# A change to a kernel

A Trainium2 kernel in raw Bass. Each change is traced through the code before it is run; then its result is given, and at the end why.

## The inputs

From the reference program:

~~~python
kernel_name = 'mk_adj_resnorm_d1_adj_64_a9d521'
_drawn_inputs = setup_inputs
def setup_inputs(seed: int = 0):
    np.random.seed(seed)
    _w = jnp.asarray
    def _rec_inputs():
        import jax
        import jax.numpy as jnp
        _gk = jax.random.key(seed)
        x = -9.806e-05 + 1 * jax.random.normal(jax.random.fold_in(_gk, 1), (8192, 64), jnp.float32)
        _a = jax.random.bernoulli(jax.random.fold_in(_gk, 2), 0.000976562, (8192, 8192))
        adj = _a.astype(jnp.int32)
        return x, adj
    x, adj = _rec_inputs()
    def _L0_gnn_setup():
        import jax, jax.numpy as jnp
        import numpy as np
        ALPHA = 0.2
        NEG_BIG = -9000000000000000.0
        key = jax.random.key(seed)
        k1, k2, k3, k4, k5 = jax.random.split(key, 5)
        N, M, F_in, F_out = (8192, 8192, 64, 64)
        item_embs = jax.random.normal(k1, (N, F_in), dtype=jnp.float32)
        entity_embs = jax.random.normal(k2, (M, F_in), dtype=jnp.float32)
        adj = jax.random.randint(k3, (N, M), 0, 2, dtype=jnp.int32)
        W = jax.random.normal(k4, (F_in, F_out), dtype=jnp.float32)
        a = jax.random.normal(k5, (2 * F_out, 1), dtype=jnp.float32)
        return {'item_embs': item_embs, 'entity_embs': entity_embs, 'adj': adj, 'W': W, 'a': a}
    _L0_gnn_all = _L0_gnn_setup()
    _L0_gnn_in = {k: v for k, v in _L0_gnn_all.items() if k in ('entity_embs', 'W', 'a', )}
    del _L0_gnn_all
    return {
        "x": x,
        "adj": adj,
        "L0_gnn_entity_embs": _L0_gnn_in["entity_embs"],
        "L0_gnn_W": _L0_gnn_in["W"],
        "L0_gnn_a": _L0_gnn_in["a"],
    }
def setup_inputs(seed=0):
    import zlib
    import numpy as np
    out = dict(_drawn_inputs(seed))
    spreads = {}
    factors = {}
    for name, (base, spread) in spreads.items():
        noise = np.random.default_rng([zlib.crc32(name.encode()), seed]).standard_normal(out[name].shape)
        drawn = base * np.exp(spread * noise) if base else spread * noise
        out[name] = jnp.asarray(drawn.astype(out[name].dtype))
    for name, factor in factors.items():
        out[name] = (out[name] * factor).astype(out[name].dtype)
    return out
~~~

## The kernel

This version passes the check below.

~~~python
import concourse.bass as bass
from concourse import mybir
from contextlib import ExitStack
def gat_resnorm_kernel(
    nc: bass.Bass,
    x: bass.AP,
    adj: bass.AP,
    ent: bass.AP,
    w: bass.AP,
    a: bass.AP,
    out: bass.AP,
):
    fp32 = mybir.dt.float32
    bf16 = mybir.dt.bfloat16
    ALU = mybir.AluOpType
    ACT = mybir.ActivationFunctionType
    AX = mybir.AxisListType
    P = 128
    N, F = x.shape
    M = ent.shape[0]
    SB = 512
    NB = SB // P
    NS = N // SB
    NT = M // P
    NC = 4
    QC = M // NC
    CT = QC // P
    LH = 2
    LB = NB // LH
    HC = QC // LH
    SLOTS = 6
    TURN = 3
    NQ = NC * NB
    G = 32
    ALPHA = 0.2
    LIFT = 2.0 ** 40
    UNIT = 2.0 ** -43
    NEAR = 2.0 ** -40
    EPS = 1e-5
    RING = 16
    GT = 4
    NG = NT // GT
    NH = NT // 2
    PAIRS = 14
    SINGLES = NT - 2 * PAIRS
    BANKS = 3
    assert SINGLES % BANKS == 0
    units = []
    for n in range(PAIRS):
        units.append((len(units) and units[-1][0] + units[-1][1], 2))
        for _ in range((n + 1) * SINGLES // PAIRS - n * SINGLES // PAIRS):
            units.append((units[-1][0] + units[-1][1], 1))
    NU = len(units)
    AHEAD = 2
    HOLD = 4
    def first_of(k):
        return units[k][0]
    def end_of(k):
        return units[k][0] + units[k][1]
    def is_pair(k):
        return units[k][1] == 2
    def nth_pair(k):
        return sum(is_pair(m) for m in range(k))
    def nth_single(k):
        return k - nth_pair(k)
    def pieces_by(k):
        done, budget = 0, 0
        for m in range(min(k, NU + 4)):
            for _ in range(2):
                if done < 3 * NG and m >= HOLD:
                    tiles = done // 3 * GT + (2, 4, 4)[done % 3]
                    if m >= NU + 1 or tiles <= (end_of(m - 1) if m <= NU else NT):
                        done += 1
        return done
    x_rows = x.rearrange("(p n) f -> p n f", p=P)
    out_rows = out.rearrange("(p n) f -> p n f", p=P)
    adj_rows = adj.rearrange("(p n) m -> p n m", p=P)
    ent_tiles = ent.rearrange("(t p) f -> p t f", p=P)
    ctx = ExitStack()
    with ctx:
        def sb(name, shape, dt):
            return ctx.enter_context(nc.sbuf_tensor(name, shape, dt))
        def pb(name, shape, dt):
            return ctx.enter_context(nc.psum_tensor(name, shape, dt))
        def sem(name):
            return ctx.enter_context(nc.semaphore(name))
        marks = [sb(f"marks{i}", [P, NB, QC], bf16) for i in range(SLOTS)]
        v_bcast = sb("v_bcast", [P, M], bf16)
        ent_sb = sb("ent_sb", [P, NT, F], fp32)
        probs = sb("probs", [P, RING, SB], fp32)
        w8_bcast = sb("w8_bcast", [P, TURN, SB], fp32)
        w8_diag = sb("w8_diag", [P, SB], fp32)
        shift_diag = sb("shift_diag", [P, TURN, NB, P], bf16)
        hsum = sb("hsum", [P, SB], fp32)
        den_sb = sb("den_sb", [P, SB], fp32)
        x_all = sb("x_all", [P, N // P, F], fp32)
        y_a = sb("y_a", [P, NB, F], fp32)
        y_b = sb("y_b", [P, NB, F], fp32)
        y_c = sb("y_c", [P, NB, F], fp32)
        ident_f = sb("ident_f", [P, P], fp32)
        ident_b = sb("ident_b", [P, P], bf16)
        per_g = sb("per_g", [P, 1], fp32)
        ones_f = sb("ones_f", [P, P], fp32)
        fold = sb("fold", [P, F], fp32)
        v_col = sb("v_col", [P, NT], fp32)
        nv8_col = sb("nv8_col", [P, NT], fp32)
        v8_col = sb("v8_col", [P, NT], fp32)
        vk_col = sb("vk_col", [P, NT], fp32)
        v2k_col = sb("v2k_col", [P, NT], fp32)
        v_min = sb("v_min", [P, 1], fp32)
        v_min_p = sb("v_min_p", [P, 1], fp32)
        k_col = sb("k_col", [P, 1], fp32)
        w_col = sb("w_col", [P, N // P], fp32)
        mean_ent = sb("mean_ent", [P, 1, F], fp32)
        w_cur = sb("w_cur", [P, NB], fp32)
        w8_cur = sb("w8_cur", [P, NB, 1], fp32)
        e_cur = sb("e_cur", [P, NB, 1], fp32)
        vmax_part = sb("vmax_part", [P, TURN, NB, NC], fp32)
        junk = sb("junk", [P, 2, QC], bf16)
        g_a = sb("g_a", [P, NB], fp32)
        g_b = sb("g_b", [P, NB], fp32)
        e_a = sb("e_a", [P, NB, 1], fp32)
        e_b = sb("e_b", [P, NB, 1], fp32)
        e_flag = sb("e_flag", [P, NB, 1], fp32)
        e_rstd = sb("e_rstd", [P, NB, 1], fp32)
        minus_one = sb("minus_one", [P, 1, 1], fp32)
        near_col = sb("near_col", [P, 1], fp32)
        minus_half = sb("minus_half", [P, NB, 1], fp32)
        x_prod = probs[:, 0:8, :].rearrange("p a n -> p (a n)").rearrange("p (n f) -> p n f", f=F)
        prod = marks[4][:, :, :].rearrange("p b m -> p (b m)").bitcast(fp32).rearrange("p (n f) -> p n f", f=F)
        early = marks[5][:, :, :].rearrange("p b m -> p (b m)").bitcast(fp32)
        w_in = early[0:F, 0:F]
        wT = early[0:F, 64:64 + F]
        a_in = early[0:F, 128:130]
        a_wide = early[0:F, 256:256 + 2 * P].rearrange("p (c n) -> p c n", c=2)
        wa = early[:, 512:512 + 2 * F].rearrange("p (c o f) -> p c o f", c=2, o=1)
        v_rows = early[:, 768:768 + NC * P // 2].bitcast(bf16).rearrange("p (c n) -> p c n", c=NC)
        mean_w = early[:, 1280:1280 + P]
        pair_ps = pb("pair_ps", [P, 2, SB], fp32)
        single_ps = [pb(f"single_ps{i}", [P, SB], fp32) for i in range(BANKS)]
        h_ps = pb("h_ps", [P, SB], fp32)
        epi_ps = pb("epi_ps", [P, NB, P], fp32)
        den_ps = pb("den_ps", [P, SB], fp32)
        misc_ps = epi_ps[:, :, :].rearrange("p b f -> p (b f)")
        wide_ps = [single_ps[0][:, :], single_ps[1][:, :], single_ps[2][:, :], pair_ps[:, 0, :], pair_ps[:, 1, :]]
        adj_loaded = [[sem(f"adj_loaded{i}{h}") for h in range(LH)] for i in range(SLOTS)]
        const_loaded = sem("const_loaded")
        x_all_loaded = sem("x_all_loaded")
        ent_loaded = [sem(f"ent_loaded{c}") for c in range(NC)]
        v_step = sem("v_step")
        v_turned = sem("v_turned")
        v_rows_ready = sem("v_rows_ready")
        v_bcast_ps_ready = sem("v_bcast_ps_ready")
        v_bcast_ready = sem("v_bcast_ready")
        v_min_step = sem("v_min_step")
        v_min_ps_ready = sem("v_min_ps_ready")
        banks_flagged = sem("banks_flagged")
        act_cleaned = sem("act_cleaned")
        pool_const = sem("pool_const")
        pro_dve = sem("pro_dve")
        pro_pe = sem("pro_pe")
        cleaned = sem("cleaned")
        maxed = sem("maxed")
        w8_step = sem("w8_step")
        w8_diag_ready = sem("w8_diag_ready")
        w8_ps_ready = sem("w8_ps_ready")
        w8_ready = sem("w8_ready")
        guard_step = sem("guard_step")
        shift_ready = sem("shift_ready")
        pair_written = sem("pair_written")
        single_written = sem("single_written")
        masked = sem("masked")
        exp_done = sem("exp_done")
        pv_done = sem("pv_done")
        h_copied = sem("h_copied")
        epi_ready = sem("epi_ready")
        epi_step = sem("epi_step")
        elu_exp = sem("elu_exp")
        pool_epi_step = sem("pool_epi_step")
        out_stored = sem("out_stored")
        PRO_DVE = 8
        NGUARD = 6
        NEPI = 8
        NPOOL, POOL_H, POOL_SUM, POOL_SQUARE = 11, 3, 7, 9
        W8_AT, WIDE_AT = 30, 36
        DIVIDE_AT, MEAN_AT, VARIANCE_AT = 20, 38, 48
        EXP_AT = 27
        H_AT, SUM_AT, CENTRE_AT, NORM_AT = 22, 30, 43, 53
        TURN_FROM = 8
        def slot(s, c):
            return (s * NC + c) % SLOTS
        def loads_of_slot(s, c):
            return (s * NC + c) // SLOTS + 1
        STEP = NT // NQ
        MAX_AHEAD, CLEAN_AHEAD, MAX_T = 1, 3, 1
        GUARD_AT = (NQ - MAX_AHEAD - 1) * STEP + MAX_T
        BY_ACT = 5, 7, 9, 11, 13, 15
        def cleaned_before(n):
            return n - sum(q < n for q in BY_ACT)
        block = ctx.enter_context(nc.Block())
        @block.sync
        def _(sp):
            sp.dma_start(w_in, w).then_inc(const_loaded, 16)
            for c in range(2):
                sp.dma_start(a_in[:, c:c + 1], a[c * F:(c + 1) * F, :]).then_inc(const_loaded, 16)
            for c in range(NC):
                sp.dma_start(ent_sb[:, c * CT:(c + 1) * CT, :], ent_tiles[:, c * CT:(c + 1) * CT, :])\
                    .then_inc(ent_loaded[c], 16)
            sp.dma_start(x_all[:, :, :], x_rows).then_inc(x_all_loaded, 16)
            for s in range(NS):
                sp.wait_ge(pool_epi_step, (s + 1) * NPOOL)
                sp.dma_start(out_rows[:, s * NB:(s + 1) * NB, :], y_b[:, :, :]).then_inc(out_stored, 16)
            sp.wait_ge(out_stored, 16 * NS)
        @block.gpsimd
        def _(pool):
            def load_rows(c):
                for h in range(LH):
                    pool.dma_start(marks[slot(0, c)][:, h * LB:(h + 1) * LB, :],
                                   adj_rows[:, h * LB:(h + 1) * LB, c * QC:(c + 1) * QC])\
                        .then_inc(adj_loaded[slot(0, c)][h], 16)
            def load_columns(s, c, h):
                at = c * QC + h * HC
                pool.dma_start(marks[slot(s, c)][:, :, h * HC:(h + 1) * HC],
                               adj_rows[:, s * NB:(s + 1) * NB, at:at + HC])\
                    .then_inc(adj_loaded[slot(s, c)][h], 16)
            pool.memset(ident_f[:, :], 0.0).then_inc(pool_const, 1)
            pool.wait_ge(pool_const, 1)
            pool.affine_select(out=ident_f[:, :], in_=ident_f[:, :], compare_op=ALU.not_equal, fill=1.0,
                               base=0, pattern=[[-1, P]], channel_multiplier=1).then_inc(pool_const, 1)
            pool.memset(ones_f[:, :], 1.0).then_inc(pool_const, 1)
            pool.memset(mean_w, 1.0 / M).then_inc(pool_const, 1)
            pool.memset(minus_half[:, :, :], -0.5).then_inc(pool_const, 1)
            pool.memset(per_g[:, :], 1.0 / G).then_inc(pool_const, 1)
            pool.memset(v_rows, 0.0).then_inc(pool_const, 1)
            pool.memset(minus_one[:, :, :], -1.0).then_inc(pool_const, 1)
            pool.memset(near_col[:, :], NEAR).then_inc(pool_const, 1)
            pool.wait_ge(ent_loaded[NC - 2], 16)
            for c in range(NC):
                load_rows(c)
            pool.wait_ge(v_step, 2 * NC)
            for h in range(LH):
                load_columns(1, 0, h)
            def chained(ins, count):
                ins.then_inc(pool_epi_step, 1)
                pool.wait_ge(pool_epi_step, count)
            def diagonal(out, col):
                return pool.tensor_tensor(out, ident_f[:, :].rearrange("p (o n) -> p o n", o=1)
                                          .broadcast_to([P, NB, P]), col.broadcast_to([P, NB, P]), ALU.mult)
            def diag_w8(s):
                pool.wait_ge(w8_step, (s + 1) * 2)
                if s:
                    pool.wait_ge(w8_ps_ready, s)
                diagonal(w8_diag[:, :].rearrange("p (b n) -> p b n", b=NB), w8_cur[:, :, :])\
                    .then_inc(w8_diag_ready, 1)
            def diag_shift(s):
                pool.wait_ge(guard_step, (s + 1) * NGUARD)
                diagonal(shift_diag[:, s % TURN, :, :], e_cur[:, :, :]).then_inc(shift_ready, 1)
            def rows_of(col):
                return col.broadcast_to([P, NB, F])
            def h_and_x(s):
                n = s * NPOOL
                pool.wait_ge(epi_step, s * NEPI + 4)
                if s:
                    pool.wait_ge(out_stored, s * 16)
                chained(pool.tensor_tensor(y_b[:, :, :], mean_ent[:, :, :].broadcast_to([P, NB, F]),
                                           rows_of(e_flag[:, :, :]), ALU.mult), n + 1)
                chained(pool.tensor_tensor(y_a[:, :, :], y_a[:, :, :], y_b[:, :, :], ALU.add), n + 2)
                pool.tensor_tensor(y_a[:, :, :], y_a[:, :, :], x_all[:, s * NB:(s + 1) * NB, :], ALU.add)\
                    .then_inc(pool_epi_step, 1)
            def elu_and_x(s):
                n = s * NPOOL
                pool.wait_ge(elu_exp, (s + 1) * 2)
                chained(pool.tensor_tensor(y_a[:, :, :], y_a[:, :, :], y_b[:, :, :], ALU.add), n + 4)
                chained(pool.tensor_tensor(y_a[:, :, :], y_a[:, :, :], y_c[:, :, :], ALU.add), n + 5)
                chained(pool.tensor_tensor(y_a[:, :, :], y_a[:, :, :], minus_one[:, :, :].broadcast_to([P, NB, F]),
                                           ALU.add), n + 6)
                pool.tensor_tensor(y_a[:, :, :], y_a[:, :, :], x_all[:, s * NB:(s + 1) * NB, :], ALU.add)\
                    .then_inc(pool_epi_step, 1)
            def centre(s):
                n = s * NPOOL
                pool.wait_ge(epi_step, s * NEPI + 6)
                chained(pool.tensor_tensor(y_a[:, :, :], y_a[:, :, :], rows_of(e_b[:, :, :]), ALU.add), n + 8)
                pool.tensor_tensor(y_b[:, :, :], y_a[:, :, :], y_a[:, :, :], ALU.mult).then_inc(pool_epi_step, 1)
            def normalise(s):
                n = s * NPOOL
                pool.wait_ge(epi_step, (s + 1) * NEPI)
                chained(pool.tensor_tensor(e_rstd[:, :, :], e_a[:, :, :], minus_half[:, :, :], ALU.pow), n + 10)
                pool.tensor_tensor(y_b[:, :, :], y_a[:, :, :], rows_of(e_rstd[:, :, :]), ALU.mult)\
                    .then_inc(pool_epi_step, 1)
            def period(s):
                for t in range(NT):
                    if s:
                        if t == H_AT:
                            h_and_x(s - 1)
                        if t == SUM_AT:
                            elu_and_x(s - 1)
                        if t == CENTRE_AT:
                            centre(s - 1)
                        if t == NORM_AT:
                            normalise(s - 1)
                    if t % (CT // LH) == CT // LH - 1:
                        i = t // (CT // LH)
                        chunk = SLOTS + s * NC + i // LH
                        if chunk < NS * NC:
                            pool.wait_ge(masked, s * NT + t + 1)
                            load_columns(*divmod(chunk, NC), i % LH)
                    if t == W8_AT and s + 1 < NS:
                        diag_w8(s + 1)
                    if t == GUARD_AT and s + 1 < NS:
                        diag_shift(s + 1)
            diag_w8(0)
            pool.wait_ge(pro_pe, 3)
            pool.wait_ge(pro_dve, PRO_DVE)
            for h in range(LH):
                load_columns(1, 1, h)
            diag_shift(0)
            for s in range(NS):
                period(s)
            h_and_x(NS - 1)
            elu_and_x(NS - 1)
            centre(NS - 1)
            normalise(NS - 1)
        @block.scalar
        def _(act):
            def copy_w8(s):
                act.wait_ge(w8_ps_ready, s + 1)
                nc.scalar.activation(w8_bcast[:, s % TURN, :], misc_ps[:, :], ACT.Copy).then_inc(w8_ready, 1)
            def clean(q):
                c, b = divmod(q, NB)
                act.wait_ge(adj_loaded[slot(0, c)][b // LB], 16)
                piece = marks[slot(0, c)][:, b, :]
                nc.scalar.activation(piece, piece, ACT.Relu, scale=-1.0, bias=1.0).then_inc(act_cleaned, 1)
                act.wait_ge(act_cleaned, 2 * BY_ACT.index(q) + 1)
                nc.scalar.activation(piece, piece, ACT.Identity, bias=near_col[:, 0:1]).then_inc(act_cleaned, 1)
            def copy_h(s):
                act.wait_ge(pv_done, (s + 1) * 3 * NG)
                if s:
                    act.wait_ge(epi_ready, s * NB)
                nc.scalar.activation(den_sb[:, :], den_ps[:, :], ACT.Copy)
                nc.scalar.activation(hsum[:, :], h_ps[:, :], ACT.Copy).then_inc(h_copied, 1)
            def exp_of_h(s):
                act.wait_ge(pool_epi_step, s * NPOOL + POOL_H)
                nc.scalar.activation(y_b[:, :, :], y_a[:, :, :], ACT.Relu, scale=-1.0).then_inc(elu_exp, 1)
                act.wait_ge(elu_exp, s * 2 + 1)
                nc.scalar.activation(y_c[:, :, :], y_b[:, :, :], ACT.Exp, scale=-1.0).then_inc(elu_exp, 1)
            def relu(s, k):
                t, n = first_of(k), nth_single(k)
                if s or n >= BANKS:
                    act.wait_ge(exp_done, exps_before_single(s, n))
                nc.scalar.activation(single_ps[n % BANKS][:, :], w8_bcast[:, s % TURN, :], ACT.Relu,
                                     bias=v8_col[:, t:t + 1]).then_inc(single_written, 1)
            def exps_before_single(s, n):
                m = [j for j in range(NU) if not is_pair(j)]
                return s * NT + end_of(m[n - BANKS]) - (NT if n < BANKS else 0)
            def exp(s, k):
                t, e = first_of(k), end_of(k)
                act.wait_ge(masked, s * NT + e)
                group = (e - 1) // GT
                if s or e > RING:
                    act.wait_ge(pv_done, s * 3 * NG + (group - RING // GT + 1) * 3)
                if is_pair(k):
                    if t % RING < RING - 1:
                        nc.scalar.activation(probs[:, t % RING:t % RING + 2, :], pair_ps[:, :, :], ACT.Exp)\
                            .then_inc(exp_done, 2)
                    else:
                        nc.scalar.activation(probs[:, RING - 1, :], pair_ps[:, 0, :], ACT.Exp).then_inc(exp_done, 1)
                        nc.scalar.activation(probs[:, 0, :], pair_ps[:, 1, :], ACT.Exp).then_inc(exp_done, 1)
                else:
                    nc.scalar.activation(probs[:, t % RING, :], single_ps[nth_single(k) % BANKS][:, :], ACT.Exp,
                                         bias=v2k_col[:, t:t + 1]).then_inc(exp_done, 1)
            def period(s):
                for u in range(NU):
                    t, e = first_of(u), end_of(u)
                    if u + AHEAD < NU:
                        if not is_pair(u + AHEAD):
                            relu(s, u + AHEAD)
                    elif s + 1 < NS and not is_pair(u + AHEAD - NU):
                        relu(s + 1, u + AHEAD - NU)
                    exp(s, u)
                    if s:
                        if u == HOLD - 2:
                            copy_h(s - 1)
                        if t <= EXP_AT < e:
                            exp_of_h(s - 1)
                    if s + 1 < NS and t <= WIDE_AT + 3 < e:
                        copy_w8(s + 1)
            for m in range(NT // NB):
                act.wait_ge(v_bcast_ps_ready, m + 1)
                nc.scalar.activation(v_bcast[:, m * SB:(m + 1) * SB], wide_ps[m % 5], ACT.Copy, scale=UNIT)\
                    .then_inc(v_bcast_ready, 1)
            copy_w8(0)
            for q in BY_ACT:
                clean(q)
            act.wait_ge(banks_flagged, 1)
            act.wait_ge(w8_ready, 1)
            for u in range(AHEAD):
                if not is_pair(u):
                    relu(0, u)
            for s in range(NS):
                period(s)
            copy_h(NS - 1)
            exp_of_h(NS - 1)
        @block.vector
        def _(dve):
            def chained(ins, semaphore, count):
                ins.then_inc(semaphore, 1)
                dve.wait_ge(semaphore, count)
            dve.wait_ge(pool_const, 9)
            nc.vector.tensor_copy(ident_b[:, :], ident_f[:, :]).then_inc(pro_dve, 1)
            nc.vector.tensor_tensor(fold[:, :], ident_f[:, 0:F], ident_f[:, F:2 * F], ALU.add).then_inc(pro_dve, 1)
            dve.wait_ge(const_loaded, 48)
            for c in range(2):
                ins = nc.vector.tensor_scalar(a_wide[:, c, :], ones_f[0:F, :], a_in[:, c:c + 1], None, ALU.mult)
            ins.then_inc(pro_dve, 1)
            dve.wait_ge(pro_pe, 1)
            nc.vector.tensor_copy(wT, misc_ps[0:F, 0:F]).then_inc(pro_dve, 1)
            dve.wait_ge(pro_pe, 2)
            chained(nc.vector.tensor_copy(wa[:, :, 0, :],
                                          misc_ps[:, 128:128 + 2 * F].rearrange("p (c f) -> p c f", c=2)),
                    pro_dve, 5)
            for c in range(NC + 1):
                tiles = slice(c * CT, (c + 1) * CT)
                if c < NC:
                    dve.wait_ge(ent_loaded[c], 16)
                    chained(nc.vector.tensor_tensor(prod[:, tiles, :], ent_sb[:, tiles, :],
                                                    wa[:, 1, :, :].broadcast_to([P, CT, F]), ALU.mult),
                            v_step, 2 * c + 1)
                    nc.vector.tensor_reduce(v_col[:, tiles], prod[:, tiles, :], AX.X, ALU.add).then_inc(v_step, 1)
                if c:
                    dve.wait_ge(v_turned, c)
                    nc.vector.tensor_copy(v_rows[0:CT, c - 1, :], epi_ps[0:CT, 0, :]).then_inc(v_rows_ready, 1)
            nc.vector.tensor_reduce(v_min_p[:, :], v_col[:, :], AX.X, ALU.min).then_inc(v_min_step, 1)
            nc.vector.tensor_scalar(v8_col[:, :], v_col[:, :], 1.0 - ALPHA, None, ALU.mult)
            nc.vector.tensor_scalar(nv8_col[:, :], v_col[:, :], -(1.0 - ALPHA), None, ALU.mult)
            dve.wait_ge(v_min_ps_ready, 1)
            chained(nc.vector.tensor_reduce(v_min[:, :], misc_ps[:, 0:P], AX.X, ALU.min), v_min_step, 2)
            chained(nc.vector.tensor_scalar(k_col[:, :], v_min[:, :], -ALPHA, 2.0, ALU.mult, ALU.add),
                    v_min_step, 3)
            nc.vector.tensor_scalar(vk_col[:, :], v_col[:, :], k_col[:, 0:1], None, ALU.add)
            nc.vector.tensor_scalar(v2k_col[:, :], v_col[:, :], ALPHA, k_col[:, 0:1], ALU.mult, ALU.add)\
                .then_inc(v_min_step, 1)
            def w_of_items():
                dve.wait_ge(x_all_loaded, 16)
                chained(nc.vector.tensor_tensor(x_prod, x_all[:, :, :],
                                                wa[:, 0, :, :].broadcast_to([P, N // P, F]), ALU.mult), pro_dve, 6)
                chained(nc.vector.tensor_reduce(w_col[:, :], x_prod, AX.X, ALU.add), pro_dve, 7)
            def clean(p):
                s, n = divmod(p, NQ)
                c, q = divmod(n, NB)
                if s == 0:
                    dve.wait_ge(adj_loaded[slot(0, c)][q // LB], 16)
                    piece = marks[slot(0, c)][:, q, :]
                else:
                    h, pair = divmod(q, LH)
                    dve.wait_ge(adj_loaded[slot(s, c)][h], loads_of_slot(s, c) * 16)
                    piece = marks[slot(s, c)][:, pair * LB:(pair + 1) * LB, h * HC:(h + 1) * HC]
                nc.vector.tensor_scalar(piece, piece, 0.0, NEAR, ALU.is_le, ALU.add).then_inc(cleaned, 1)
            def row_max(m):
                s, q = divmod(m, NQ)
                c, b = divmod(q, NB)
                if s == 0 and q in BY_ACT:
                    dve.wait_ge(act_cleaned, 2 * BY_ACT.index(q) + 2)
                elif s == 0:
                    dve.wait_ge(cleaned, cleaned_before(m + 1))
                else:
                    dve.wait_ge(cleaned, cleaned_before(s * NQ + c * NB + LB + b // LB + 1))
                if m >= 2:
                    dve.wait_ge(maxed, m - 1)
                nc.vector.tensor_tensor_reduce(out=junk[:, q % 2, :], in0=v_bcast[:, c * QC:(c + 1) * QC],
                                               in1=marks[slot(s, c)][:, b, :], scale=1.0,
                                               scalar=-3.0e38, op0=ALU.subtract, op1=ALU.max,
                                               accum_out=vmax_part[:, s % TURN, b, c:c + 1]).then_inc(maxed, 1)
            def w8_of(s):
                chained(nc.vector.tensor_copy(w_cur[:, :], w_col[:, s * NB:(s + 1) * NB]), w8_step, s * 2 + 1)
                nc.vector.tensor_scalar(w8_cur[:, :, 0], w_cur[:, :], 1.0 - ALPHA, None, ALU.mult)\
                    .then_inc(w8_step, 1)
            def guard(s):
                n = s * NGUARD
                dve.wait_ge(maxed, (s + 1) * NQ)
                chained(nc.vector.tensor_reduce(g_a[:, :], vmax_part[:, s % TURN, :, :], AX.X, ALU.max), guard_step, n + 1)
                chained(nc.vector.tensor_scalar(g_b[:, :], g_a[:, :], 1.0 / UNIT, NEAR / UNIT, ALU.mult, ALU.add),
                        guard_step, n + 2)
                chained(nc.vector.scalar_tensor_tensor(out=g_a[:, :], in0=g_b[:, :], scalar=v_min[:, 0:1],
                                                       in1=w_cur[:, :], op0=ALU.max, op1=ALU.add), guard_step, n + 3)
                chained(nc.vector.scalar_tensor_tensor(out=g_b[:, :], in0=g_a[:, :], scalar=ALPHA, in1=g_a[:, :],
                                                       op0=ALU.mult, op1=ALU.max), guard_step, n + 4)
                chained(nc.vector.scalar_tensor_tensor(out=g_a[:, :], in0=w_cur[:, :], scalar=ALPHA, in1=g_b[:, :],
                                                       op0=ALU.mult, op1=ALU.subtract), guard_step, n + 5)
                nc.vector.tensor_scalar(e_cur[:, :, 0], g_a[:, :], k_col[:, 0:1], LIFT, ALU.subtract, ALU.mult)\
                    .then_inc(guard_step, 1)
            def wide(col):
                return col.broadcast_to([P, NB, F])
            def divide(s):
                n = s * NEPI
                h, den = epi_ps[:, :, 0:F], epi_ps[:, :, F:F + 1]
                dve.wait_ge(epi_ready, (s + 1) * NB)
                if s:
                    dve.wait_ge(pool_epi_step, s * NPOOL)
                chained(nc.vector.tensor_scalar(e_flag[:, :, :], den, 0.0, None, ALU.is_equal), epi_step, n + 1)
                chained(nc.vector.tensor_tensor(e_a[:, :, :], den, e_flag[:, :, :], ALU.add), epi_step, n + 2)
                chained(nc.vector.reciprocal(e_b[:, :, :], e_a[:, :, :]), epi_step, n + 3)
                nc.vector.tensor_tensor(y_a[:, :, :], h, wide(e_b[:, :, :]), ALU.mult).then_inc(epi_step, 1)
            def mean_of_y(s):
                n = s * NEPI
                dve.wait_ge(pool_epi_step, s * NPOOL + POOL_SUM)
                chained(nc.vector.tensor_reduce(e_a[:, :, 0], y_a[:, :, :], AX.X, ALU.add), epi_step, n + 5)
                nc.vector.tensor_scalar(e_b[:, :, :], e_a[:, :, :], -1.0 / F, None, ALU.mult).then_inc(epi_step, 1)
            def variance(s):
                n = s * NEPI
                dve.wait_ge(pool_epi_step, s * NPOOL + POOL_SQUARE)
                chained(nc.vector.tensor_reduce(e_b[:, :, 0], y_b[:, :, :], AX.X, ALU.add), epi_step, n + 7)
                nc.vector.tensor_scalar(e_a[:, :, :], e_b[:, :, :], 1.0 / F, EPS, ALU.mult, ALU.add)\
                    .then_inc(epi_step, 1)
            def write_pair(s, u):
                t, n = first_of(u), nth_pair(u)
                pairs = [m for m in range(NU) if is_pair(m)]
                if n:
                    dve.wait_ge(exp_done, s * NT + end_of(pairs[n - 1]))
                elif s:
                    dve.wait_ge(exp_done, (s - 1) * NT + end_of(pairs[-1]))
                for i in range(2):
                    nc.vector.tensor_scalar(pair_ps[:, i, :], w8_bcast[:, s % TURN, :], nv8_col[:, t + i:t + i + 1],
                                            vk_col[:, t + i:t + i + 1], ALU.max, ALU.add).then_inc(pair_written, 1)
            def period(s):
                for t in range(NT):
                    if t == 0:
                        dve.wait_ge(w8_ready, s + 1)
                    for u in range(NU):
                        if is_pair(u) and first_of(u) == t:
                            write_pair(s, u)
                    if t % STEP == MAX_T:
                        n = (s + 1) * NQ + t // STEP
                        if n + CLEAN_AHEAD < NS * NQ:
                            clean(n + CLEAN_AHEAD)
                        if n + MAX_AHEAD < NS * NQ:
                            row_max(n + MAX_AHEAD)
                    if s:
                        if t == DIVIDE_AT:
                            divide(s - 1)
                        if t == MEAN_AT:
                            mean_of_y(s - 1)
                        if t == VARIANCE_AT:
                            variance(s - 1)
                    if s + 1 < NS and t == W8_AT:
                        w8_of(s + 1)
                    if s + 1 < NS and t == GUARD_AT:
                        guard(s + 1)
            w_of_items()
            w8_of(0)
            clean(0)
            for n in range(NQ):
                if n + 1 not in BY_ACT:
                    clean(n + 1)
                if n % NB == 0:
                    dve.wait_ge(v_bcast_ready, n + NB)
                row_max(n)
                if n == NQ - 4:
                    dve.wait_ge(pro_pe, 3)
                    chained(nc.vector.tensor_reduce(mean_ent[:, 0, :], h_ps[:, :].rearrange("p (t f) -> p f t", f=F),
                                                    AX.X, ALU.add), pro_dve, PRO_DVE)
            guard(0)
            for n in range(1, CLEAN_AHEAD):
                clean(NQ + n)
            row_max(NQ)
            dve.wait_ge(banks_flagged, 1)
            for s in range(NS):
                period(s)
            divide(NS - 1)
            mean_of_y(NS - 1)
            variance(NS - 1)
        @block.tensor
        def _(pe):
            def broadcast_v(c):
                for t in range(CT):
                    m = (c * CT + t) // NB
                    if t % NB == 0 and m >= 5:
                        pe.wait_ge(v_bcast_ready, m - 5 + 1)
                    mm = nc.tensor.matmul(wide_ps[m % 5][:, t % NB * P:(t % NB + 1) * P],
                                          ident_b[:, t:t + 1].broadcast_to([P, P]), v_rows[:, c, :],
                                          start=True, stop=True)
                    if t % NB == NB - 1:
                        mm.then_inc(v_bcast_ps_ready, 1)
            pe.wait_ge(pool_const, 9)
            pe.wait_ge(const_loaded, 48)
            nc.tensor.matmul(misc_ps[0:F, 0:F], w_in, ident_f[0:F, 0:F], start=True, stop=True).then_inc(pro_pe, 1)
            pe.wait_ge(pro_dve, 4)
            for c in range(2):
                mm = nc.tensor.matmul(misc_ps[:, 128 + c * F:128 + (c + 1) * F], a_wide[:, c, :], wT,
                                      start=True, stop=True)
            mm.then_inc(pro_pe, 1)
            for c in range(NC):
                pe.wait_ge(v_step, 2 * (c + 1))
                if c:
                    pe.wait_ge(v_rows_ready, c)
                nc.tensor.matmul(epi_ps[0:CT, 0, :], v_col[:, c * CT:(c + 1) * CT], ident_f[:, :],
                                 start=True, stop=True).then_inc(v_turned, 1)
                if c:
                    broadcast_v(c - 1)
            pe.wait_ge(v_rows_ready, NC)
            pe.wait_ge(v_min_step, 1)
            nc.tensor.matmul(misc_ps[:, 0:P], v_min_p[:, 0:1].broadcast_to([P, P]), ident_f[:, :],
                             start=True, stop=True).then_inc(v_min_ps_ready, 1)
            broadcast_v(NC - 1)
            for t in range(0, NT, SB // F):
                mm = nc.tensor.matmul(h_ps[:, :], mean_w, ent_sb[:, t:t + SB // F, :], start=(t == 0),
                                      stop=(t + SB // F == NT))
            mm.then_inc(pro_pe, 1)
            pe.wait_ge(v_bcast_ready, NT // NB)
            for bank in wide_ps:
                mm = nc.tensor.matmul(bank, ident_b[:, :], ident_b[:, :].rearrange("p (o n) -> p o n", o=1)
                                      .broadcast_to([P, NB, P]), start=True, stop=True)
            mm.then_inc(banks_flagged, 1)
            def turn_marks(s, u):
                for i in range(units[u][1]):
                    t = first_of(u) + i
                    if is_pair(u):
                        bank = pair_ps[:, i, :]
                        pe.wait_ge(pair_written, (s * PAIRS + nth_pair(u)) * 2 + i + 1)
                    else:
                        bank = single_ps[nth_single(u) % BANKS][:, :]
                        pe.wait_ge(single_written, s * SINGLES + nth_single(u) + 1)
                    if t == 0:
                        pe.wait_ge(shift_ready, s + 1)
                    for b in range(NB):
                        for g in range(P // F):
                            at = t % CT * P + g * F
                            mm = nc.tensor.matmul(bank[g * F:(g + 1) * F, b * P:(b + 1) * P],
                                                  marks[slot(s, t // CT)][:, b, at:at + F],
                                                  shift_diag[:, s % TURN, b, :], start=False, stop=True,
                                                  skip_group_check=True)
                    mm.then_inc(masked, 1)
            def weighted(s, pair):
                pe.wait_ge(exp_done, s * NT + 2 * pair + 2)
                for i in range(2):
                    t = 2 * pair + i
                    mm = nc.tensor.matmul(h_ps[i * F:(i + 1) * F, :], ent_sb[:, t, :], probs[:, t % RING, :],
                                          start=(pair == 0), stop=(pair == NH - 1), skip_group_check=True)
                mm.then_inc(pv_done, 1)
            def counted(s, group):
                for i in range(GT):
                    mm = nc.tensor.matmul(den_ps[i * G:(i + 1) * G, :], ones_f[:, 0:G],
                                          probs[:, (group * GT + i) % RING, :], start=(group == 0),
                                          stop=(group == NG - 1), skip_group_check=True)
                mm.then_inc(pv_done, 1)
            def products(s, k):
                for n in range(pieces_by(k), pieces_by(k + 1)):
                    if n == 0 and s:
                        pe.wait_ge(h_copied, s)
                    if n % 3 < 2:
                        weighted(s, n // 3 * 2 + n % 3)
                    else:
                        counted(s, n // 3)
            def guard_w8(s):
                pe.wait_ge(w8_diag_ready, s + 1)
                if s > 1:
                    pe.wait_ge(epi_step, (s - 2) * NEPI + 4)
                nc.tensor.matmul(misc_ps[:, :], ones_f[:, :], w8_diag[:, :], start=True, stop=True)\
                    .then_inc(w8_ps_ready, 1)
            def turn(s, b):
                if b == 0:
                    pe.wait_ge(h_copied, s + 1)
                    pe.wait_ge(w8_ready, s + 1)
                nc.tensor.matmul(epi_ps[:, b, 0:F], hsum[:, b * P:(b + 1) * P], fold[:, :], start=True, stop=True)
                nc.tensor.matmul(epi_ps[:, b, F:F + 1], den_sb[:, b * P:(b + 1) * P], per_g[:, :],
                                 start=True, stop=True).then_inc(epi_ready, 1)
            def period(s):
                for u in range(NU):
                    t, e = first_of(u), end_of(u)
                    if u + AHEAD < NU:
                        turn_marks(s, u + AHEAD)
                    elif s + 1 < NS:
                        turn_marks(s + 1, u + AHEAD - NU)
                    if s:
                        products(s - 1, NU + u)
                    products(s, u)
                    if s and TURN_FROM <= u < TURN_FROM + NB:
                        turn(s - 1, u - TURN_FROM)
                    if s + 1 < NS and t <= WIDE_AT < e:
                        guard_w8(s + 1)
            guard_w8(0)
            for u in range(AHEAD):
                turn_marks(0, u)
            for s in range(NS):
                period(s)
            for u in range(4):
                products(NS - 1, NU + u)
            for b in range(NB):
                turn(NS - 1, b)
_INS = ["x", "adj", "L0_gnn_entity_embs", "L0_gnn_W", "L0_gnn_a"]
def kernel(**inputs):
    import numpy as _np
    import concourse.bacc as _bacc
    from concourse import mybir as _mybir
    from concourse.bass_utils import run_bass_kernel_spmd as _run
    nc = _bacc.Bacc("TRN2", target_bir_lowering=False, num_devices=1)
    arrays, args = {}, []
    for name in _INS:
        a = _np.ascontiguousarray(inputs[name])
        arrays[f"in_{name}_dram"] = a
        args.append(nc.dram_tensor(f"in_{name}_dram", a.shape, _mybir.dt.from_np(a.dtype), kind="ExternalInput").ap())
    shape = tuple(inputs["x"].shape)
    out = nc.dram_tensor("out_0_dram", shape, _mybir.dt.float32, kind="ExternalOutput").ap()
    gat_resnorm_kernel(nc, *args, out)
    r = _run(nc, [arrays], core_ids=[0])
    return r.results[0]["out_0_dram"]
~~~

## The check

Each version is built for the chip and then run in the instruction-level simulator with its race detector on. The run must end, and the outputs must be finite and agree with the reference within bounds. A version can fail by a data race, a semaphore race, a deadlock, NaN or inf, wrong values, a read of memory that it has not written, or a refusal by the build. The simulator fills memory that was never written with NaN and refuses most reads of bytes that still belong to an earlier tile.

## Change 1, to the kernel above

~~~diff
--- before.py
+++ after.py
@@ -41,7 +41,7 @@
     GT = 4
     NG = NT // GT
     NH = NT // 2
-    PAIRS = 14
+    PAIRS = 11
     SINGLES = NT - 2 * PAIRS
     BANKS = 3
     assert SINGLES % BANKS == 0
@@ -89,7 +89,8 @@
         ent_sb = sb("ent_sb", [P, NT, F], fp32)
         probs = sb("probs", [P, RING, SB], fp32)
         w8_bcast = sb("w8_bcast", [P, TURN, SB], fp32)
-        w8_diag = sb("w8_diag", [P, SB], fp32)
+        w8_col = sb("w8_col", [P, N // P], fp32)
+        w8_rows = sb("w8_rows", [N // P, P], fp32)
         shift_diag = sb("shift_diag", [P, TURN, NB, P], bf16)
         hsum = sb("hsum", [P, SB], fp32)
         den_sb = sb("den_sb", [P, SB], fp32)
@@ -112,8 +113,6 @@
         k_col = sb("k_col", [P, 1], fp32)
         w_col = sb("w_col", [P, N // P], fp32)
         mean_ent = sb("mean_ent", [P, 1, F], fp32)
-        w_cur = sb("w_cur", [P, NB], fp32)
-        w8_cur = sb("w8_cur", [P, NB, 1], fp32)
         e_cur = sb("e_cur", [P, NB, 1], fp32)
         vmax_part = sb("vmax_part", [P, TURN, NB, NC], fp32)
         junk = sb("junk", [P, 2, QC], bf16)
@@ -161,10 +160,10 @@
         pro_pe = sem("pro_pe")
         cleaned = sem("cleaned")
         maxed = sem("maxed")
-        w8_step = sem("w8_step")
-        w8_diag_ready = sem("w8_diag_ready")
-        w8_ps_ready = sem("w8_ps_ready")
-        w8_ready = sem("w8_ready")
+        w8_turned = sem("w8_turned")
+        w8_rows_ready = sem("w8_rows_ready")
+        w8_kept = sem("w8_kept")
+        w8_ready = [sem(f"w8_ready{i}") for i in range(TURN)]
         guard_step = sem("guard_step")
         shift_ready = sem("shift_ready")
         pair_written = sem("pair_written")
@@ -182,10 +181,9 @@
         NGUARD = 6
         NEPI = 8
         NPOOL, POOL_H, POOL_SUM, POOL_SQUARE = 11, 3, 7, 9
-        W8_AT, WIDE_AT = 30, 36
-        DIVIDE_AT, MEAN_AT, VARIANCE_AT = 20, 38, 48
-        EXP_AT = 27
-        H_AT, SUM_AT, CENTRE_AT, NORM_AT = 22, 30, 43, 53
+        DIVIDE_AT, MEAN_AT, VARIANCE_AT = 24, 42, 51
+        EXP_AT = 31
+        H_AT, SUM_AT, CENTRE_AT, NORM_AT = 26, 34, 46, 54
         TURN_FROM = 8
         def slot(s, c):
             return (s * NC + c) % SLOTS
@@ -197,6 +195,7 @@
         BY_ACT = 5, 7, 9, 11, 13, 15
         def cleaned_before(n):
             return n - sum(q < n for q in BY_ACT)
+        w8_kept_rows = nc.dram_tensor("w8_kept_rows", [N // P, P], fp32).ap()
         block = ctx.enter_context(nc.Block())
         @block.sync
         def _(sp):
@@ -207,7 +206,18 @@
                 sp.dma_start(ent_sb[:, c * CT:(c + 1) * CT, :], ent_tiles[:, c * CT:(c + 1) * CT, :])\
                     .then_inc(ent_loaded[c], 16)
             sp.dma_start(x_all[:, :, :], x_rows).then_inc(x_all_loaded, 16)
+            def load_w8(s):
+                rows = w8_kept_rows[s * NB:(s + 1) * NB, :].rearrange("(o b) p -> o (b p)", o=1)
+                sp.dma_start(w8_bcast[:, s % TURN, :], rows.broadcast_to([P, SB])).then_inc(w8_ready[s % TURN], 16)
+            sp.wait_ge(w8_rows_ready, 2)
+            sp.dma_start(w8_kept_rows, w8_rows[:, :]).then_inc(w8_kept, 16)
+            sp.wait_ge(w8_kept, 16)
+            for s in range(TURN):
+                load_w8(s)
             for s in range(NS):
+                if TURN <= s + 2 < NS:
+                    sp.wait_ge(exp_done, s * NT)
+                    load_w8(s + 2)
                 sp.wait_ge(pool_epi_step, (s + 1) * NPOOL)
                 sp.dma_start(out_rows[:, s * NB:(s + 1) * NB, :], y_b[:, :, :]).then_inc(out_stored, 16)
             sp.wait_ge(out_stored, 16 * NS)
@@ -246,12 +256,6 @@
             def diagonal(out, col):
                 return pool.tensor_tensor(out, ident_f[:, :].rearrange("p (o n) -> p o n", o=1)
                                           .broadcast_to([P, NB, P]), col.broadcast_to([P, NB, P]), ALU.mult)
-            def diag_w8(s):
-                pool.wait_ge(w8_step, (s + 1) * 2)
-                if s:
-                    pool.wait_ge(w8_ps_ready, s)
-                diagonal(w8_diag[:, :].rearrange("p (b n) -> p b n", b=NB), w8_cur[:, :, :])\
-                    .then_inc(w8_diag_ready, 1)
             def diag_shift(s):
                 pool.wait_ge(guard_step, (s + 1) * NGUARD)
                 diagonal(shift_diag[:, s % TURN, :, :], e_cur[:, :, :]).then_inc(shift_ready, 1)
@@ -304,11 +308,8 @@
                         if chunk < NS * NC:
                             pool.wait_ge(masked, s * NT + t + 1)
                             load_columns(*divmod(chunk, NC), i % LH)
-                    if t == W8_AT and s + 1 < NS:
-                        diag_w8(s + 1)
                     if t == GUARD_AT and s + 1 < NS:
                         diag_shift(s + 1)
-            diag_w8(0)
             pool.wait_ge(pro_pe, 3)
             pool.wait_ge(pro_dve, PRO_DVE)
             for h in range(LH):
@@ -322,9 +323,6 @@
             normalise(NS - 1)
         @block.scalar
         def _(act):
-            def copy_w8(s):
-                act.wait_ge(w8_ps_ready, s + 1)
-                nc.scalar.activation(w8_bcast[:, s % TURN, :], misc_ps[:, :], ACT.Copy).then_inc(w8_ready, 1)
             def clean(q):
                 c, b = divmod(q, NB)
                 act.wait_ge(adj_loaded[slot(0, c)][b // LB], 16)
@@ -345,6 +343,8 @@
                 nc.scalar.activation(y_c[:, :, :], y_b[:, :, :], ACT.Exp, scale=-1.0).then_inc(elu_exp, 1)
             def relu(s, k):
                 t, n = first_of(k), nth_single(k)
+                if n == 0:
+                    act.wait_ge(w8_ready[s % TURN], (s // TURN + 1) * 16)
                 if s or n >= BANKS:
                     act.wait_ge(exp_done, exps_before_single(s, n))
                 nc.scalar.activation(single_ps[n % BANKS][:, :], w8_bcast[:, s % TURN, :], ACT.Relu,
@@ -382,17 +382,13 @@
                             copy_h(s - 1)
                         if t <= EXP_AT < e:
                             exp_of_h(s - 1)
-                    if s + 1 < NS and t <= WIDE_AT + 3 < e:
-                        copy_w8(s + 1)
             for m in range(NT // NB):
                 act.wait_ge(v_bcast_ps_ready, m + 1)
                 nc.scalar.activation(v_bcast[:, m * SB:(m + 1) * SB], wide_ps[m % 5], ACT.Copy, scale=UNIT)\
                     .then_inc(v_bcast_ready, 1)
-            copy_w8(0)
             for q in BY_ACT:
                 clean(q)
             act.wait_ge(banks_flagged, 1)
-            act.wait_ge(w8_ready, 1)
             for u in range(AHEAD):
                 if not is_pair(u):
                     relu(0, u)
@@ -470,21 +466,17 @@
                                                in1=marks[slot(s, c)][:, b, :], scale=1.0,
                                                scalar=-3.0e38, op0=ALU.subtract, op1=ALU.max,
                                                accum_out=vmax_part[:, s % TURN, b, c:c + 1]).then_inc(maxed, 1)
-            def w8_of(s):
-                chained(nc.vector.tensor_copy(w_cur[:, :], w_col[:, s * NB:(s + 1) * NB]), w8_step, s * 2 + 1)
-                nc.vector.tensor_scalar(w8_cur[:, :, 0], w_cur[:, :], 1.0 - ALPHA, None, ALU.mult)\
-                    .then_inc(w8_step, 1)
             def guard(s):
-                n = s * NGUARD
+                n, w_now = s * NGUARD, w_col[:, s * NB:(s + 1) * NB]
                 dve.wait_ge(maxed, (s + 1) * NQ)
                 chained(nc.vector.tensor_reduce(g_a[:, :], vmax_part[:, s % TURN, :, :], AX.X, ALU.max), guard_step, n + 1)
                 chained(nc.vector.tensor_scalar(g_b[:, :], g_a[:, :], 1.0 / UNIT, NEAR / UNIT, ALU.mult, ALU.add),
                         guard_step, n + 2)
                 chained(nc.vector.scalar_tensor_tensor(out=g_a[:, :], in0=g_b[:, :], scalar=v_min[:, 0:1],
-                                                       in1=w_cur[:, :], op0=ALU.max, op1=ALU.add), guard_step, n + 3)
+                                                       in1=w_now, op0=ALU.max, op1=ALU.add), guard_step, n + 3)
                 chained(nc.vector.scalar_tensor_tensor(out=g_b[:, :], in0=g_a[:, :], scalar=ALPHA, in1=g_a[:, :],
                                                        op0=ALU.mult, op1=ALU.max), guard_step, n + 4)
-                chained(nc.vector.scalar_tensor_tensor(out=g_a[:, :], in0=w_cur[:, :], scalar=ALPHA, in1=g_b[:, :],
+                chained(nc.vector.scalar_tensor_tensor(out=g_a[:, :], in0=w_now, scalar=ALPHA, in1=g_b[:, :],
                                                        op0=ALU.mult, op1=ALU.subtract), guard_step, n + 5)
                 nc.vector.tensor_scalar(e_cur[:, :, 0], g_a[:, :], k_col[:, 0:1], LIFT, ALU.subtract, ALU.mult)\
                     .then_inc(guard_step, 1)
@@ -524,7 +516,7 @@
             def period(s):
                 for t in range(NT):
                     if t == 0:
-                        dve.wait_ge(w8_ready, s + 1)
+                        dve.wait_ge(w8_ready[s % TURN], (s // TURN + 1) * 16)
                     for u in range(NU):
                         if is_pair(u) and first_of(u) == t:
                             write_pair(s, u)
@@ -541,12 +533,10 @@
                             mean_of_y(s - 1)
                         if t == VARIANCE_AT:
                             variance(s - 1)
-                    if s + 1 < NS and t == W8_AT:
-                        w8_of(s + 1)
                     if s + 1 < NS and t == GUARD_AT:
                         guard(s + 1)
             w_of_items()
-            w8_of(0)
+            nc.vector.tensor_scalar(w8_col[:, :], w_col[:, :], 1.0 - ALPHA, None, ALU.mult).then_inc(w8_rows_ready, 1)
             clean(0)
             for n in range(NQ):
                 if n + 1 not in BY_ACT:
@@ -554,6 +544,9 @@
                 if n % NB == 0:
                     dve.wait_ge(v_bcast_ready, n + NB)
                 row_max(n)
+                if n == 0:
+                    dve.wait_ge(w8_turned, 1)
+                    nc.vector.tensor_copy(w8_rows[:, :], epi_ps[0:N // P, 0, :]).then_inc(w8_rows_ready, 1)
                 if n == NQ - 4:
                     dve.wait_ge(pro_pe, 3)
                     chained(nc.vector.tensor_reduce(mean_ent[:, 0, :], h_ps[:, :].rearrange("p (t f) -> p f t", f=F),
@@ -601,6 +594,10 @@
             nc.tensor.matmul(misc_ps[:, 0:P], v_min_p[:, 0:1].broadcast_to([P, P]), ident_f[:, :],
                              start=True, stop=True).then_inc(v_min_ps_ready, 1)
             broadcast_v(NC - 1)
+            pe.wait_ge(w8_rows_ready, 1)
+            pe.wait_ge(v_min_step, 2)
+            nc.tensor.matmul(epi_ps[0:N // P, 0, :], w8_col[:, :], ident_f[:, :], start=True, stop=True)\
+                .then_inc(w8_turned, 1)
             for t in range(0, NT, SB // F):
                 mm = nc.tensor.matmul(h_ps[:, :], mean_w, ent_sb[:, t:t + SB // F, :], start=(t == 0),
                                       stop=(t + SB // F == NT))
@@ -650,16 +647,11 @@
                         weighted(s, n // 3 * 2 + n % 3)
                     else:
                         counted(s, n // 3)
-            def guard_w8(s):
-                pe.wait_ge(w8_diag_ready, s + 1)
-                if s > 1:
-                    pe.wait_ge(epi_step, (s - 2) * NEPI + 4)
-                nc.tensor.matmul(misc_ps[:, :], ones_f[:, :], w8_diag[:, :], start=True, stop=True)\
-                    .then_inc(w8_ps_ready, 1)
             def turn(s, b):
                 if b == 0:
                     pe.wait_ge(h_copied, s + 1)
-                    pe.wait_ge(w8_ready, s + 1)
+                    if s:
+                        pe.wait_ge(epi_step, (s - 1) * NEPI + 4)
                 nc.tensor.matmul(epi_ps[:, b, 0:F], hsum[:, b * P:(b + 1) * P], fold[:, :], start=True, stop=True)
                 nc.tensor.matmul(epi_ps[:, b, F:F + 1], den_sb[:, b * P:(b + 1) * P], per_g[:, :],
                                  start=True, stop=True).then_inc(epi_ready, 1)
@@ -675,9 +667,6 @@
                     products(s, u)
                     if s and TURN_FROM <= u < TURN_FROM + NB:
                         turn(s - 1, u - TURN_FROM)
-                    if s + 1 < NS and t <= WIDE_AT < e:
-                        guard_w8(s + 1)
-            guard_w8(0)
             for u in range(AHEAD):
                 turn_marks(0, u)
             for s in range(NS):
~~~

### Trace

1. Hunks in order.
- `PAIRS = 11`: SINGLES 42, NU 53; reshapes the unit list, pair and single PSUM banks, and `pieces_by`.
- `w8_diag`, `w_cur`, `w8_cur` go; `w8_col` [128,64] and `w8_rows` [64,128] come.
- Semaphores: `w8_turned`, `w8_rows_ready`, `w8_kept`, three `w8_ready`.
- Epilogue positions move; a DRAM tensor `w8_kept_rows` [64,128] appears.
- SP stores the rows, then broadcasts strips into `w8_bcast`.
- Pool loses `diag_w8`, ACT loses `copy_w8`; `relu` waits when n == 0.
- DVE: `guard` reads `w_col`; `w8_col` is computed once; `w8_rows` is copied out of `epi_ps`.
- PE: one transpose into `epi_ps`; `guard_w8` goes; `turn` waits on `epi_step`.

2. Units. `(n + 1) * 42 // 11 - n * 42 // 11` gives 3,4,4,4,4,3,4,4,4,4,4, which sum to 42. Pair units are 0,4,9,14,19,24,28,33,38,43,48, starting at tiles 0,5,11,17,23,29,34,40,46,52,58. 42 % 3 is 0, so single banks rotate cleanly across strips. In `exp`, t % 16 is 0,5,11,1,7,13,2,8,14,4,10: no pair straddles the ring end, and 14 covers slots 14 and 15.

3. Do all 48 product pieces issue before `copy_h` needs them? At m=4, `end_of(3)` is 5, so pieces needing 2 and 4 tiles go. At m=5, `end_of(4)` is 7: pieces needing 4 and 6 go. The count then keeps up, since two pieces per unit exceed the arrival rate. At m=52, `end_of(51)` is 63, leaving pieces 47 and 48, and m=53 issues both. That is `products(s - 1, NU)` at u=0 of the next period. `copy_h` runs at u=2 and waits `pv_done` 48(s+1), which is met. The next strip's first piece, at u=4, waits `h_copied`, after ACT's u=2.

4. Is the ring wait in `exp` met? For e=63, group 15 asks for groups up to 11, hence 36 pieces; PE by u=50 has issued more. For the first units of strip s, group 0 asks 48s-9 and group 3 asks 48s; u=0 of PE provides the whole 48s.

5. Transpose. PE `matmul(epi_ps[0:N // P, 0, :], w8_col, ident_f)` gives w8_col.T, [64,128]; fp32 operands in SBUF, output in one bank. Who orders `w8_col`? DVE writes it and raises `w8_rows_ready` to 1; PE waits 1. It follows the reduce chained on `pro_dve` 7, so `w_col` is complete. Does the write collide with DVE's read of `misc_ps[:, 0:P]` in the same bank? That read raises `v_min_step` to 2, and PE waits 2; both counters have DVE alone as incrementer. DVE's copy waits `w8_turned` 1, then raises `w8_rows_ready` to 2.

6. Could that introduce a cycle in the prologue? DVE's wait sits after `row_max(0)`, which needs `v_bcast_ready` 4. PE reaches the transpose after `broadcast_v(3)`, which needs only ACT's leading copy loop. PE's wait for `w8_rows_ready` 1 needs DVE past `v_min_ps_ready`, which PE raised earlier, and x, loaded by SP without waits. Pool's `pro_pe` 3 and `pro_dve` 8 come afterwards, and no wait points back.

7. DRAM trip. SP waits 2, stores `w8_rows`, waits `w8_kept` 16, then loads. The Trainium skill's DMA page says the full increment of 16 means all data has landed and that a shared queue does not order a DMA that reads what an earlier one wrote; this wait is therefore the required one. Row 4s+b, column p holds w8 for `w_col[p, 4s+b]`; flattened, column b*128+p matches the old b-major layout. The source step of 0 over 128 partitions is a repeated source, which that page allows; the destination names each element once.

8. Slot reuse in `w8_bcast`. At s=1 SP waits `exp_done` 64 and loads strip 3 into slot 0. All strip 0 exps follow `masked`, which follows `single_written` and `pair_written`, so every ACT and DVE read of slot 0 is complete. At s=13 it waits 832 and loads 15 into slot 0, last read in strip 12. The same chain puts both consumers' waits on 16 before the increment to 32, and only one load per semaphore is in flight. Thresholds are (s//3+1)*16: strips 0–2 at 16, 3 at 32, 15 at 96; loads per slot agree.

9. Does every reader wait? DVE waits at t=0 before its first pair. ACT's first single is unit 1, n=0, called at u=-1 equivalent (prologue) or u=52 of the previous period, and it waits there. The removed ACT chain also protected `v8_col`; now `w8_ready` follows `w8_rows_ready` 2, raised by DVE after those columns. `v2k_col` is covered by `masked`, behind `shift_ready` and `guard(0)`.

10. SP liveness. At loop s it has stored s-1, during period s, when `exp_done` s*64 is already certain. The load of s+2 is first needed at the end of period s+1. The `pool_epi_step` wait at loop s does not block an earlier need, and `out_stored` is still raised before the next `h_and_x`.

11. PSUM reuse in `epi_ps`. `turn(s)` waits `h_copied` s+1 and, for s≥1, `epi_step` (s-1)*8+4, the fourth step of `divide(s-1)` that last reads the bank. For s=0, DVE's `w8_rows` copy precedes `w8_ready`, hence relu, exp, `pv_done` and `h_copied`. That closes the removed `w8_ready` wait too.

12. Schedule positions. DVE `divide` at t=24 needs PE u=11, which looks ahead to unit 13; pair unit 9 was written at t=11. ACT `exp_of_h` is at unit 25 (tile 31), Pool `h_and_x` at 26 after the load at 23. DVE at 42 needs Pool at 34, which needs ACT unit 25. PE then stalls at u=36 for unit 38 (tile 46), with tiles through 45 masked, beyond Pool's 32. Variance at 51 needs Pool 46, whose preceding load at 39 needs `masked` 40; PE reaches tile 51 before wanting pair 52. `normalise` at 54 follows, before Pool's 57 `diag_shift`. PE's u=51 needs that and DVE's next t=0; Pool's load at 55 needs tile 55 only.

13. Other removals. `guard` reading `w_col` has no later writer. `e_cur` overwriting at t=57 follows DVE's `exp_done` waits of strip s, behind `shift_ready`. SBUF use shrinks, and PSUM stays at eight banks.

14. Forecast: no fault was found. The riskiest new access is the broadcast load over a used `w8_bcast` slot, closed by `sp.wait_ge(exp_done, s * NT)`. What remains open is the default kind of the new DRAM tensor, on which the Trainium skill does not say. A pass is expected.

Verdict before the run: it passes the check (chance of passing: 88 in 100).

### Result

The version passed the check. It also gave the right result on a Trainium2 chip.

## Why change 1 passed

A near version failed with a semaphore race:

~~~text
SemaphoreRace: Activation (I-846) waits for semaphore $135 w8_ready >= 16, which can be met by SP (I-63) (incremented it to 16) and also by SP (I-65) (incremented it to 48): on hardware the wait may pass after either.
~~~

From that version to this one:

~~~diff
--- before.py
+++ after.py
@@ -164,5 +164,5 @@
         w8_rows_ready = sem("w8_rows_ready")
         w8_kept = sem("w8_kept")
-        w8_ready = sem("w8_ready")
+        w8_ready = [sem(f"w8_ready{i}") for i in range(TURN)]
         guard_step = sem("guard_step")
         shift_ready = sem("shift_ready")
@@ -209,5 +209,5 @@
             def load_w8(s):
                 rows = w8_kept_rows[s * NB:(s + 1) * NB, :].rearrange("(o b) p -> o (b p)", o=1)
-                sp.dma_start(w8_bcast[:, s % TURN, :], rows.broadcast_to([P, SB])).then_inc(w8_ready, 16)
+                sp.dma_start(w8_bcast[:, s % TURN, :], rows.broadcast_to([P, SB])).then_inc(w8_ready[s % TURN], 16)
             sp.wait_ge(w8_rows_ready, 2)
             sp.dma_start(w8_kept_rows, w8_rows[:, :]).then_inc(w8_kept, 16)
@@ -345,5 +345,5 @@
                 t, n = first_of(k), nth_single(k)
                 if n == 0:
-                    act.wait_ge(w8_ready, (s + 1) * 16)
+                    act.wait_ge(w8_ready[s % TURN], (s // TURN + 1) * 16)
                 if s or n >= BANKS:
                     act.wait_ge(exp_done, exps_before_single(s, n))
@@ -517,5 +517,5 @@
                 for t in range(NT):
                     if t == 0:
-                        dve.wait_ge(w8_ready, (s + 1) * 16)
+                        dve.wait_ge(w8_ready[s % TURN], (s // TURN + 1) * 16)
                     for u in range(NU):
                         if is_pair(u) and first_of(u) == t:
~~~

The easiest place to break was the signalling of the strip loads. SP issues three `load_w8` DMAs back to back in `for s in range(TURN)`, with no wait between them, and a wait must mean one particular strip has landed.

In the near version all of them added 16 to one `w8_ready`. The message says ACT's wait for 16 could be met by I-63, which took it to 16, and also by I-65, which took it to 48. I-63 and I-65 are likely the loads of strips 0 and 2. The DMA page gives the rule: DMAs in flight that share a semaphore can fill each other's count, since each of up to 16 engines adds its own 1, so 16 need not mean strip 0 has landed.

This version uses `.then_inc(w8_ready[s % TURN], 16)` and waits `(s // TURN + 1) * 16`. Each of the first three loads has its own semaphore. The second load on a semaphore, strip 3, is issued only after `sp.wait_ge(exp_done, s * NT)` at 64. Those exps follow `masked`, hence the strip 0 relus and pair writes, which stand behind the ACT and DVE waits for 16. So the increment to 32 is ordered after the waits for 16, and the same wait keeps the new bytes from overwriting strip 0 while it is read.

The trace in hindsight. The forecast was right. Step 8 decided it: "only one load per semaphore is in flight", with the chain through `exp_done`; the near version's message confirms that this was the live risk. Step 3's "pieces 47 and 48" is right when the 48 pieces are counted from one; in the code's numbering, from zero, they are 46 and 47. Its claim that two pieces per unit exceed the arrival rate holds: 48 pieces for 64 tiles are 0.75 per tile, so 1.5 for a pair unit. The result settles step 14's doubt about the kind-less `dram_tensor`: it built and ran, on the chip too.

To carry over. When one DMA stream replaces an engine's copies, several loads are issued without a wait between them, and a wait must mean that one particular load has landed, check that each load in flight has its own semaphore, and that the next load on that semaphore is ordered after the waits on the previous count or after the increments that those waits counted.
